# A change to a kernel

A Trainium2 kernel in raw Bass. Each change is traced through the code before it is run; then its result is given, and at the end why.

## The inputs

From the reference program:

~~~python
kernel_name = 'mk_sandwich_d1_jaxref_r4_44d4f3'
~~~

The reference program's inputs, by name, type and shape:

~~~text
L0_attn_hidden_states: float32 [2, 1024, 512]
L0_attn_Wq: float32 [512, 512]
L0_attn_bq: float32 [512]
L0_attn_Wk: float32 [512, 512]
L0_attn_bk: float32 [512]
L0_attn_Wv: float32 [512, 512]
L0_attn_bv: float32 [512]
L0_ffn_Wg: float32 [512, 8]
L0_ffn_W1: float32 [8, 512, 704]
L0_ffn_W3: float32 [8, 512, 704]
L0_ffn_W2: float32 [8, 704, 512]
L0_ffn_sw1: float32 [512, 704]
L0_ffn_sw3: float32 [512, 704]
L0_ffn_sw2: float32 [704, 512]
~~~

## The kernel

This version passes the check below. Parts that the changes do not touch are left out, as marked.

~~~python
from contextlib import ExitStack
import concourse.bass as bass
from concourse import mybir
ALU = mybir.AluOpType
ACT = mybir.ActivationFunctionType
AXX = mybir.AxisListType.X
F32 = mybir.dt.float32
F32R = mybir.dt.float32r
BF16 = mybir.dt.bfloat16
U32 = mybir.dt.uint32
P = 128
T = 2048
SEQ = 1024
D = 512
HEADS = 16
HD = 32
NB = 8
E = 8
H = 704
CAP = 256
TOP = 62
EPS = 1e-5
# ... lines 23 to 28 stand in the diff
class Slot:
    def __init__(self, sem):
        self.sem, self.count = sem, 0
    def next(self):
        self.count += 16
        return Mark(self.sem, self.count)
class Ring:
    def __init__(self, bufs, slots=None, first=()):
        self.bufs, self.n = bufs, -1
        self.busy = [list(first) for _ in bufs]
        self.slots = slots
    def take(self):
        self.n += 1
        i = self.n % len(self.bufs)
        free, self.busy[i] = self.busy[i], []
        return i, self.bufs[i], free
class Queues:
    def __init__(self, sems):
        self.q = {e: [] for e in ("pe", "dve", "act", "pool", "sp")}
        self.sem = sems
        self.count = {e: 0 for e in sems}
    def do(self, e, fn, after=(), mark=True):
        inc = None
        out = None
        if mark:
            self.count[e] += 1
            inc = (self.sem[e], 1)
            out = Mark(self.sem[e], self.count[e])
        self.q[e].append((tuple(after), fn, inc))
        return out
    def dma(self, e, slot, fn, after=()):
        m = slot.next()
        self.q[e].append((tuple(after), fn, (slot.sem, 16)))
        return m
    def emit(self, e, eng):
        reached = {}
        for after, fn, inc in self.q[e]:
            need = {}
            for m in after:
                if m is not None and m.count > need.get(id(m.sem), (0, None))[0]:
# ... lines 69 to 74 left out
            if inc is not None:
                ins.then_inc(inc[0], inc[1])
def sandwich(nc, x, wq, bq, wk, bk, wv, bv, wg, w1, w3, w2, s1, s3, s2, out):
    xf = x.rearrange("b t d -> (b t) d")
# ... lines 79 to 85 stand in the diff
    shd = nc.dram_tensor("scr_sh", (T, D), F32, kind="Internal").ap()
    xdd = nc.dram_tensor("scr_xd", (E * CAP, D), F32, kind="Internal").ap()
    h2d = nc.dram_tensor("scr_h2", (T // 2, D), F32, kind="Internal").ap()
    oed = nc.dram_tensor("scr_oe", (E * CAP, D), F32, kind="Internal").ap()
    qrows = qtok.rearrange("t (h d) -> (t h) d", d=HD)
    crows = ctxd.rearrange("t (h d) -> (t h) d", d=HD)
    with ExitStack() as top:
        sems = {e: top.enter_context(nc.semaphore(f"s_{e}")) for e in ("pe", "dve", "act", "pool")}
        Q = Queues(sems)
        do, dma = Q.do, Q.dma
        names = iter(range(1000))
        def slot():
# ... lines 98 to 105 stand in the diff
            if e == "act":
                return do(e, lambda g: g.activation(dst, src, ACT.Copy), after)
            return do(e, lambda g: g.tensor_copy(dst, src), after)
        def tt(dst, a, b, op, after, e="dve"):
            return do(e, lambda g: g.tensor_tensor(dst, a, b, op), after)
        def ts(dst, a, s1_, s2_, op0, op1, after, e="dve"):
            if op1 is None:
                return do(e, lambda g: g.tensor_scalar(dst, a, s1_, None, op0), after)
            return do(e, lambda g: g.tensor_scalar(dst, a, s1_, s2_, op0, op1), after)
        def act(dst, src, fn, after, **kw):
            return do("act", lambda g: g.activation(dst, src, fn, **kw), after)
        def red(dst, src, op, after):
            return do("dve", lambda g: g.tensor_reduce(dst, src, AXX, op), after)
        def mm(ps, a, b, start, stop, after=(), mark=False):
            return do("pe", lambda g: g.matmul(ps, a, b, start=start, stop=stop, skip_group_check=True),
                      after, mark=mark)
        def tr(ps, a, idn, after=(), mark=False):
            return do("pe", lambda g: g.transpose(ps, a, idn), after, mark=mark)
        def split(hi, lo, src, e_hi, after):
            a = copy(e_hi, hi, src, after)
# ... lines 126 to 132 stand in the diff
        wghl = sb(top, "wghl", [P, 4, 2, E], F32R)
        wt8 = sb(top, "wt8", [P, E])
        e256 = sb(top, "e256", [P, E])
        mhalf = sb(top, "mhalf", [P, 1])
        FG = sb(top, "FG", [P, 16], U32)
        GK = sb(top, "GK", [P, 16])
        GC = sb(top, "GC", [P, 16, HD])
# ... lines 140 to 144 left out
        STC = Ring([sb(top, f"STC{i}", [P, 16]) for i in range(4)])
        early = ExitStack()
        tri = sb(early, "tri", [P, P])
        sel = sb(early, "sel", [P, 4, 16])
        bqk = sb(early, "bqk", [P, 2, 4])
# ... lines 150 to 158 stand in the diff
        k0 = do("pool", lambda g: g.memset(mhalf[:, :], -0.5))
        m_half = k0
# ... lines 161 to 168 stand in the diff
        k0 = do("pool", lambda g: g.affine_select(out=sel[:, :, :], in_=sel[:, :, :], compare_op=ALU.is_ge, fill=0.0,
                                                  base=0, pattern=[[128, 4], [-32, 16]], channel_multiplier=1), [k0])
        m_sel = do("pool", lambda g: g.affine_select(out=sel[:, :, :], in_=sel[:, :, :], compare_op=ALU.is_ge,
                                                     fill=0.0, base=31, pattern=[[-128, 4], [32, 16]],
                                                     channel_multiplier=-1), [k0])
        for i in range(E):
            do("pool", lambda g, i=i: g.memset(wt8[:, i:i + 1], float(E - i)))
            m_e = do("pool", lambda g, i=i: g.memset(e256[:, i:i + 1], float(CAP * i)))
        m_cst = m_e
        NRM = [sb(early, f"NRM{b}", [16, SEQ]) for b in range(2)]
        TV = [sb(early, f"TV{b}", [16, 64]) for b in range(2)]
        TI = [sb(early, f"TI{b}", [16, 64], U32) for b in range(2)]
        IDF = [sb(early, f"IDF{b}", [16, 64]) for b in range(2)]
        FD = [sb(early, f"FD{b}", [16, 2, 64]) for b in range(2)]
        FS = [sb(early, f"FS{b}", [16, 2, 64]) for b in range(2)]
# ... lines 184 to 191 stand in the diff
        def load_bias():
            dma("sp", cs, lambda g: g.dma_start(bqk[:, 0, :], bq.rearrange("(c p) -> p c", p=P),
                                                allow_slow_non_contiguous=True))
            dma("sp", cs, lambda g: g.dma_start(bqk[:, 1, :], bk.rearrange("(c p) -> p c", p=P),
# ... lines 196 to 203 left out
        def product3(ps, lh, ll, rh, rl, start, stop, after=(), mark=False):
# ... lines 205 to 208 left out
        fence = []
# ... lines 210 to 232 left out
        QS = Ring(QS0, [slot() for _ in QS0])
        KS = Ring(KS0, [slot() for _ in KS0])
        VS = Ring(VS0, [slot() for _ in VS0])
        m_ig = {}
        gs_slots = [slot() for _ in range(4)]
        gm, m_gt = [], {}
# ... lines 239 to 245 left out
        heads, vq = {}, {}
        def load_head(n, after=()):
# ... lines 248 to 251 left out
            ki, kb, kfree = KS.take()
            for part, l in enumerate((0, 1, 1)):
                mq = dma("sp", QS.slots[qi], lambda g, part=part, l=l: g.dma_start(
                    f(qb[32 * part:32 * part + 32, :]), qd[l, rows, toks]), qfree + list(after))
            for part, l in enumerate((0, 1, 0)):
                mk = dma("sp", KS.slots[ki], lambda g, part=part, l=l: g.dma_start(
                    f(kb[32 * part:32 * part + 32, :]), kd[l, rows, toks]), kfree + list(after))
            heads[n] = dict(qi=qi, q=qb, ki=ki, k=kb, mq=mq, mk=mk)
        def load_v(m, after=()):
            b, q4 = divmod(m, 4)
# ... lines 262 to 279 stand in the diff
            zt = r2[:, 4, :]
            WH = sb(st, "WH", [P, 4, 3 * D], F32R)
            WL = sb(st, "WL", [P, 4, 3 * D], F32R)
            wraw = Ring([rb[:, :, i * D:(i + 1) * D] for i in range(2)], [slot(), slot()])
            stt = Ring([sb(st, f"stt{i}", [P, 16]) for i in range(4)])
            hn = Ring([CXB[1], CXB[2], sb(st, "hn", [P, D])])
# ... lines 286 to 291 stand in the diff
            pj = Ring(banks[0:4])
            tp = Ring([banks[4], banks[5]])
            ps_n = wide[:, 0:512]
            qtp = Ring([wide[:, 512:1024]])
            xload = []
            def load_x(t):
                i, b, free = xr.take()
# ... lines 299 to 364 left out
            def proj_group(g4):
# ... lines 366 to 443 left out
                for j in range(4):
                    pi, pb, pfree = pj.take()
                    for k in range(4):
                        m_p = product3(pb[:, :], HTb[:, 0, k, j * P:(j + 1) * P], HTb[:, 1, k, j * P:(j + 1) * P],
                                       WH[:, k, 2 * D:3 * D], WL[:, k, 2 * D:3 * D], k == 0, k == 3,
# ... lines 449 to 467 stand in the diff
            def topk_round(b, r):
                N_, V_, I_ = NRM[b], TV[b], TI[b]
                prev = [tk[b]["m"]] if r else list(m_nrm[2 * b:2 * b + 2])
                v8 = V_[:, 8 * r:8 * r + 8]
                i8 = I_[:, 8 * r:8 * r + 8]
                a = do("dve", lambda g: g.max(v8, N_[:, :]), prev)
                b_ = do("dve", lambda g: g.max_index(i8, v8, N_[:, :]), [a])
                if r < 7:
                    b_ = do("dve", lambda g: g.match_replace(N_[:, :], v8, N_[:, :], -1.0), [a, b_])
                tk[b]["m"] = b_
# ... lines 478 to 542 left out
        def h_x1(t):
# ... lines 544 to 549 left out
            m_s = dma("sp", x1_slots[t % 4], lambda g: g.dma_start(x1d[t * P:(t + 1) * P, :], xb[:, :]),
# ... lines 551 to 554 left out
        def h_mean2(t):
            d = hs[t]
            d["m_r"] = norm_scale(loads[t][4][:, :], d["sb"], [d["m_x1"]])
        with ExitStack() as st:
# ... lines 559 to 592 stand in the diff
                a2 = copy("dve", GS[:, :, 64:96], G[:, r, :], [])
                a3 = tt(GS[:, :, 0:32], G[:, r, :], f(GS[:, :, 32:64]), ALU.subtract, [a1])
                wi, wb, wfree = W_.take()
                for k in range(8):
                    m_t = tr(wb[0:96, k * P:(k + 1) * P], f(GS[:, k, :]), ident[:, :],
                             [a2, a3] + wfree + begun, mark=(k == 7))
                gs_busy[:] = [m_t]
                m_gt[b] = copy("act", GT[:, r, :].rearrange("p r (z t) -> p r z t", z=3)[:, :, 0:3:2, :],
                               wb[0:96, :].rearrange("p (r z t) -> p r z t", r=8, z=2), [m_t] + begun)
# ... lines 602 to 845 stand in the diff
                for i in (2 * m, 2 * m + 1):
                    b, g = divmod(i, 8)
                    sc.append(dma("pool", sc_slots[i % 2], lambda e, b=b, g=g, i=i: e.indirect_dma_start(
                        out=crows, out_offset=bass.IndirectOffsetOnAxis(ap=ISC[:, b, g:g + 1], axis=0),
                        in_=GC[:, i, :], in_offset=None,
                        bounds_check=T * HEADS - 1, oob_is_err=False),
# ... lines 852 to 904 stand in the diff
        early.close()
        with ExitStack() as st:
            XT = Ring([sb(st, f"XT{i}", [P, 2, 4, 512], F32R) for i in range(2)])
            XL = Ring([sb(st, f"XL{i}", [P, 4, P]) for i in range(2)])
# ... lines 909 to 914 left out
            HH = sb(st, "HH", [P, 2, 6, 512], F32R)
            h2s = [slot() for _ in range(2)]
            SIL = Ring([sb(st, f"SIL{i}", [P, 512]) for i in range(2)], first=fence_ct)
# ... lines 918 to 993 left out
                def take(t, di, ps, m_p):
                    oi, ob, of = OUTR.take()
                    m_o = copy("act", ob[:, :], ps, [m_p] + of)
                    DN.busy[di].append(m_o)
                    dst = dst_of(t)
                    m_st = dma("sp", OUTR.slots[oi], lambda g: g.dma_start(dst, ob[:, :]), [m_o])
                    OUTR.busy[oi].append(m_st)
                    marks.append(m_st)
# ... lines 1002 to 1279 left out
                    def take(t, di, ps, m_p):
                        k_(t, di, ps, m_p)
                        if q == 0:
                            work()
# ... lines 1284 to 1290 left out
                    def take(t, di, ps, m_p):
                        combine(4 * g + t, ps, [m_p], lambda a: DN.busy[di].append(a))
                        if t % 2 == 1:
                            conclude(4 * g + t - 1)
                            conclude(4 * g + t)
                        if t < 2:
                            fetch(4 * g + t + 2, False)
                    down(4, hr, take)
        every = finals + stores + qkstore + qtstore + vstore + x1_marks + scat + m_sh + m_oe + h2_marks \
# ... lines 1300 to 1317 left out
def Q_last(Q, e):
    return Mark(Q.sem[e], Q.count[e])
# ... lines 1320 to 1333 left out
    for i, (shape, dtype) in enumerate(_OUTS):
# ... lines 1335 to 1340 left out
~~~

## The check

Each version is built for the chip and then run in the instruction-level simulator with its race detector on. The run must end, and the outputs must be finite and agree with the reference within bounds. A version can fail by a data race, a semaphore race, a deadlock, NaN or inf, wrong values, a read of memory that it has not written, or a refusal by the build. The simulator fills memory that was never written with NaN and refuses most reads of bytes that still belong to an earlier tile. The race detector takes semaphore waits and drains, with what follows from them, as order. Queue order serves between TensorE's matmuls and transposes, except in the row-tile case below; on another engine it does not order a compute instruction's write after an earlier compute instruction's read, whatever the distance. It also counts as data races, when nothing orders them, two engines on one PSUM bank and 32-partition quadrant, reads included; two matmuls from different row tiles of one tiling mode into one bank and quadrant; and two Pool instructions in which different Q7 cores both read or both write the same 16 partitions, the cores being counted from each operand's start partition. A wait on an engine's compute instruction covers its earlier compute instructions. Most reads of SBUF or PSUM bytes last written under another tensor's name are refused, padding included.

## Change 1, to the kernel above

~~~diff
--- before.py
+++ after.py
@@ -23,6 +23,7 @@
 SCALE = HD ** -0.5
 FAR = 4096.0
 FAR_ROW = 1048576.0
+VW = HD + 2
 class Mark:
     def __init__(self, sem, count):
         self.sem, self.count = sem, count
@@ -79,7 +80,7 @@
     outf = out.rearrange("b t d -> (b t) d")
     qd = nc.dram_tensor("scr_q", (2, D, T), F32, kind="Internal").ap()
     kd = nc.dram_tensor("scr_k", (2, D, T), F32, kind="Internal").ap()
-    vd = nc.dram_tensor("scr_v", (T, 2 * D), F32, kind="Internal").ap()
+    vd = nc.dram_tensor("scr_v", (T, HEADS * VW), F32, kind="Internal").ap()
     qtok = nc.dram_tensor("scr_qtok", (T, D), F32, kind="Internal").ap()
     ctxd = nc.dram_tensor("scr_ctx", (T, D), F32, kind="Internal").ap()
     x1d = nc.dram_tensor("scr_x1", (T, D), F32, kind="Internal").ap()
@@ -98,8 +99,10 @@
             return Slot(top.enter_context(nc.semaphore(f"d{next(names)}")))
         def sb(stack, name, shape, dt=F32):
             return stack.enter_context(nc.sbuf_tensor(name, shape, dt))
-        banks = [top.enter_context(nc.psum_tensor(f"bank{i}", [P, 512], F32)) for i in range(6)]
+        banks = [top.enter_context(nc.psum_tensor(f"bank{i}", [P, 512], F32)) for i in range(4)]
         wide = top.enter_context(nc.psum_tensor("wide", [P, 1024], F32))
+        wide2 = top.enter_context(nc.psum_tensor("wide2", [P, 1024], F32))
+        banks += [wide2[:, 0:512], wide2[:, 512:1024]]
         def f(ap):
             return ap.bitcast(F32)
         def copy(e, dst, src, after):
@@ -126,7 +129,6 @@
             b = tt(lo, src, f(hi), ALU.subtract, list(after) + [a])
             return [a, b]
         ident = sb(top, "ident", [P, P])
-        swap = sb(top, "swap", [P, P])
         trib = sb(top, "trib", [P, P], BF16)
         onesb = sb(top, "onesb", [P, P], BF16)
         wgs = sb(top, "wgs", [P, 4, E])
@@ -150,9 +152,9 @@
         bvb = sb(early, "bvb", [P, D])
         IG = sb(early, "IG", [P, 2, 8], U32)
         G = sb(early, "G", [P, 16, HD])
-        QS0 = [sb(early, f"QSe{i}", [96, SEQ], F32R) for i in range(2)]
-        KS0 = [sb(early, f"KSe{i}", [96, SEQ], F32R) for i in range(2)]
-        VS0 = [sb(early, "VSe", [P, 9, 2, 192], F32R)]
+        QS0 = [sb(early, f"QSe{i}", [97, SEQ], F32R) for i in range(2)]
+        KS0 = [sb(early, f"KSe{i}", [97, SEQ], F32R) for i in range(2)]
+        VS0 = [sb(early, "VSe", [P, 9, 4 * VW])]
         k0 = do("pool", lambda g: g.memset(ident[:, :], 0.0))
         m_id = do("pool", lambda g: g.affine_select(out=ident[:, :], in_=ident[:, :], compare_op=ALU.not_equal,
                                                     fill=1.0, base=0, pattern=[[-1, P]], channel_multiplier=1), [k0])
@@ -161,8 +163,6 @@
         k0 = do("pool", lambda g: g.memset(tri[:, :], 1.0))
         k0 = do("pool", lambda g: g.affine_select(out=tri[:, :], in_=tri[:, :], compare_op=ALU.is_ge,
                                                   fill=0.0, base=0, pattern=[[1, P]], channel_multiplier=-1), [k0])
-        do("pool", lambda g: g.tensor_copy(swap[:, 0:64], ident[:, 64:128]), [m_id])
-        m_swap = do("pool", lambda g: g.tensor_copy(swap[:, 64:128], ident[:, 0:64]), [m_id])
         m_tri = do("pool", lambda g: g.tensor_copy(trib[:, :], tri[:, :]), [k0])
         m_ones = do("pool", lambda g: g.memset(onesb[:, :], 1.0))
         k0 = do("pool", lambda g: g.memset(sel[:, :, :], 1.0))
@@ -184,8 +184,13 @@
         EQ = [sb(early, f"EQ{b}", [16, 2, 64]) for b in range(2)]
         RC = sb(early, "RC", [16, 2])
         zs = slot()
+        m_krow, k0 = [], m_cst
+        for b in KS0:
+            k0 = do("pool", lambda g, b=b: g.memset(f(b[96:97, :]), -1.0), [k0])
+            m_krow.append(k0)
+        m_kfirst = k0
         m_rc = do("pool", lambda g: g.iota(RC[:, :], [[SEQ * HEADS, 2]], base=0, channel_multiplier=1,
-                                           allow_small_or_imprecise_dtypes=True))
+                                           allow_small_or_imprecise_dtypes=True), [m_kfirst])
         cs = slot()
         m_bias = Mark(cs.sem, 64)
         m_wg = []
@@ -262,18 +267,12 @@
             vi, vb, vfree = VS.take()
             t0 = b * SEQ
             fr = vfree + list(after)
+            cols = slice(q4 * 4 * VW, (q4 + 1) * 4 * VW)
             s = VS.slots[vi]
-            def part(r, j, rows):
-                for a in range(2):
-                    v = f(vb[0:r, j, a, 64:192])
-                    w_ = vd[t0 + rows.start:t0 + rows.stop, q4 * 256 + a * 128:q4 * 256 + a * 128 + 128]
-                    if r == 128:
-                        w_ = w_.rearrange("(j p) c -> p j c", p=P)
-                    m = dma("sp", s, lambda g, v=v, w_=w_: g.dma_start(v, w_), fr)
-                return m
-            part(64, 0, slice(0, 64))
-            part(128, slice(1, 8), slice(64, 960))
-            mv = part(64, 8, slice(960, 1024))
+            dma("sp", s, lambda g: g.dma_start(vb[0:64, 0, :], vd[t0:t0 + 64, cols]), fr)
+            dma("sp", s, lambda g: g.dma_start(
+                vb[:, 1:8, :], vd[t0 + 64:t0 + 960, cols].rearrange("(j p) c -> p j c", p=P)), fr)
+            mv = dma("sp", s, lambda g: g.dma_start(vb[64:128, 8, :], vd[t0 + 960:t0 + SEQ, cols]), fr)
             vq[m] = dict(i=vi, v=vb, m=mv)
         with ExitStack() as st:
             xr = Ring([r2[:, i, :] for i in range(4)], [slot() for _ in range(4)])
@@ -286,6 +285,9 @@
             HT = Ring([sb(st, f"HT{i}", [P, 2, 4, 512], F32R) for i in range(2)])
             q32 = Ring(XXB[0:4])
             kv32 = Ring([XXB[4], CXB[0]])
+            vtr = Ring([sb(st, f"vt{i}", [P, HEADS, VW]) for i in range(2)], [slot(), slot()])
+            for b in vtr.bufs:
+                m_vone = do("pool", lambda g, b=b: g.memset(b[:, :, HD:VW], 1.0))
             hl = Ring([sb(st, f"hl{i}", [P, 2, 512], F32R) for i in range(4)], [slot() for _ in range(4)])
             sqr = Ring([sb(st, f"sq{i}", [P, 512]) for i in range(2)])
             qtr = Ring([sb(st, f"qt{i}", [P, 512]) for i in range(2)], [slot(), slot()])
@@ -449,19 +451,15 @@
                                        pfree + ready + m_w[2, 3], mark=(k == 3))
                     while late:
                         late.pop(0)()
-                    i32, vb, vfree = kv32.take()
-                    m_v = tt(vb[:, :], pb[:, :], bvb[:, :], ALU.add, [m_p, m_bias] + vfree)
+                    vi, vb, vfree = vtr.take()
+                    m_v = tt(vb[:, :, 0:HD], pb[:, :].rearrange("p (h d) -> p h d", d=HD),
+                             bvb[:, :].rearrange("p (h d) -> p h d", d=HD), ALU.add, [m_p, m_bias] + vfree)
                     pj.busy[pi].append(m_v)
                     topk_step(12 * g4 + 8 + j)
-                    li, lb, lfree = hl.take()
-                    l4 = lb[:, :, :].rearrange("p a b -> p (a b)").rearrange("p (h l d) -> p h l d", l=2, d=HD)
-                    s = split(l4[:, :, 0, :], l4[:, :, 1, :], vb[:, :].rearrange("p (h d) -> p h d", d=HD), "act",
-                              [m_v] + lfree)
-                    kv32.busy[i32] += s
                     dst = vd[tok + j * P:tok + (j + 1) * P, :]
-                    m_s = dma("sp", hl.slots[li], lambda g, dst=dst, lb=lb: g.dma_start(
-                        dst, f(lb[:, :, :]).rearrange("p l t -> p (l t)")), s)
-                    hl.busy[li].append(m_s)
+                    m_s = dma("sp", vtr.slots[vi], lambda g, dst=dst, vb=vb: g.dma_start(
+                        dst, vb[:, :, :].rearrange("p h d -> p (h d)")), [m_v, m_vone])
+                    vtr.busy[vi].append(m_s)
                     vstore.append(m_s)
                 HT.busy[hti].append(m_p)
             tk = [{} for _ in range(2)]
@@ -559,34 +557,31 @@
             def ring(name, n, shape, dt=F32, slots=False, first=fence_ps):
                 return Ring([sb(st, f"{name}{i}", shape, dt) for i in range(n)],
                             [slot() for _ in range(n)] if slots else None, first=first)
-            for r, shape in ((QS, [96, SEQ]), (KS, [96, SEQ]), (VS, [P, 9, 2, 192])):
-                for i in range(len(r.bufs), 2 if r is VS else 4):
-                    r.bufs.append(sb(st, f"late{next(names)}", shape, F32R))
+            for r, shape, n, dt in ((QS, [97, SEQ], 6, F32R), (KS, [97, SEQ], 6, F32R), (VS, [P, 9, 4 * VW], 2, F32)):
+                for i in range(len(r.bufs), n):
+                    r.bufs.append(sb(st, f"late{next(names)}", shape, dt))
                     r.busy.append(list(fence))
                     r.slots.append(slot())
-            PT = ring("PT", 4, [P, 2, 6, P], F32R)
-            PTG = ring("PTG", 3, [P, 2, 512], F32R)
-            PP = ring("PP", 4, [P, 2, 256])
-            ST = ring("ST", 6, [P, 4, 2, 2])
-            OS = ring("OS", 2, [P, 256])
-            OT = ring("OT", 2, [P, 4, HD])
+            row_slots = [slot() for _ in QS.bufs]
+            PT = ring("PT", 4, [P, 512])
+            PTG = ring("PTG", 3, [P, 512])
+            MX = ring("MX", 4, [P, NB])
+            MR = ring("MR", 4, [NB, P], F32R)
+            RS = ring("RS", 2, [P, NB])
             PG = ring("PG", 1, [P, SEQ], first=fence)
             SG = ring("SG", 2, [P, 4], first=fence)
             GS = sb(st, "GS", [P, 8, 96], F32R)
             GT = sb(st, "GT", [96, 16, 192], F32R)
-            CT = ring("CT", 8, [P, 2, P], slots=True, first=fence)
-            S_ = Ring(banks[0:2], first=fence_ps)
-            T_ = Ring(banks[2:4], first=fence_ps)
-            O_ = Ring(banks[4:6], first=fence_ps)
-            W_ = Ring([wide], first=fence_ps)
+            CT = ring("CT", 2, [P, NB, P], slots=True, first=fence)
+            W_ = Ring([wide, wide2], first=fence_ps)
+            ST_ = Ring(banks[0:2], first=fence_ps)
+            O_ = Ring(banks[2:4], first=fence_ps)
             begun = fence
-            for b in PT.bufs:
-                m_z = do("pool", lambda g, b=b: g.memset(f(b[:, :, 1, :]), 0.0), fence_ps)
-                m_z = do("pool", lambda g, b=b: g.memset(f(b[:, :, 4, :]), 0.0), fence_ps)
-            for b in VS.bufs:
-                m_z = do("pool", lambda g, b=b: g.memset(f(b[:, :, :, 0:64]), 0.0), begun)
-            m_zpt = m_z
-            m_zgt = do("pool", lambda g: g.memset(f(GT[:, :, 64:128]), 0.0), fence)
+            m_krows = {i: m for i, m in enumerate(m_krow)}
+            for i in range(len(m_krow), len(KS.bufs)):
+                m_k = do("pool", lambda g, b=KS.bufs[i]: g.memset(f(b[96:97, :]), -1.0), begun + [Q_last(Q, "pool")])
+                m_krows[i] = m_k
+            m_zgt = do("pool", lambda g: g.memset(f(GT[:, :, 64:128]), 0.0), fence + [m_k])
             def stack_q(b):
                 r = slice(8 * b, 8 * b + 8)
                 a1 = copy("dve", GS[:, :, 32:64], G[:, r, :], gm[8 * b + 4:8 * b + 8] + begun + gs_busy)
@@ -602,244 +597,169 @@
                 W_.busy[wi].append(m_gt[b])
             gs_busy = []
             ct, ctx_stored, gp = {}, {}, {}
-            pairs = {}
-            def no(self):
-                pass
-            class Local:
-                def __init__(self, i, p, s):
-                    self.i, self.p, self.s = i, p, s
-                    self.n = 2 * i + s
-                def scores(self):
-                    n, p, s = self.n, self.p, self.s
-                    hd = heads[n]
-                    self.si, sbk, sfree = S_.take()
-                    if s == 0:
-                        sti, stb, stfree = ST.take()
-                        pairs[self.i, p] = dict(sti=sti, st=stb, stfree=stfree)
-                    self.g = pairs[self.i, p]
-                    stb, stfree = self.g["st"], self.g["stfree"]
-                    for a in range(2):
-                        i = 2 * p + a
-                        lo, hi = max(0, 128 * i - 64), min(SEQ, 128 * i + 192)
-                        c0 = a * 256 + (64 if i == 0 else 0)
-                        m_s = mm(sbk[:, c0:c0 + hi - lo], hd["q"][:, i * P:(i + 1) * P], hd["k"][:, lo:hi],
-                                 True, True, [hd["mq"], hd["mk"]] + sfree, mark=(a == 1))
-                    self.v = sbk[:, :].rearrange("p (a c) -> p a c", a=2)
-                    self.rng = [(64, 256) if p == 0 and a == 0 else (0, 192) if p == 3 and a == 1 else (0, 256)
-                                for a in range(2)]
-                    if p in (0, 3):
-                        for a in range(2):
-                            l, r = self.rng[a]
-                            m_x = red(stb[:, 0, a, s:s + 1], self.v[:, a, l:r], ALU.max, [m_s] + stfree)
-                    else:
-                        m_x = red(stb[:, 0, :, s], self.v, ALU.max, [m_s] + stfree)
-                    self.m_b = ts(stb[:, 1, :, s], stb[:, 0, :, s], -SCALE, None, ALU.mult, None, [m_x])
-                    if p == 3:
-                        QS.busy[hd["qi"]].append(m_s)
-                        KS.busy[hd["ki"]].append(m_s)
-                def exps(self):
-                    stb = self.g["st"]
-                    s = self.s
-                    self.pi, self.P, pfree = PP.take()
-                    for a in range(2):
-                        l, r = self.rng[a]
-                        self.m_e = act(self.P[:, a, l:r], self.v[:, a, l:r], ACT.Exp, [self.m_b] + pfree,
-                                       bias=stb[:, 1, a, s:s + 1], scale=SCALE, accum_out=stb[:, 2, a, s:s + 1])
-                    S_.busy[self.si].append(self.m_e)
-                def turn(self):
-                    p = self.p
-                    self.ti, tb, tfree = T_.take()
-                    self.pti, self.pt, ptfree = PT.take()
-                    self.rows = []
-                    for a in range(2):
-                        for half in range(2):
-                            l = half * 128
-                            r = l + 128
-                            if p == 0 and a == 0 and half == 0:
-                                l = 64
-                            if p == 3 and a == 1 and half == 1:
-                                r = 192
-                            k = 2 * a + half
-                            self.rows.append(r - l)
-                            m_t = tr(tb[0:r - l, k * P:(k + 1) * P], self.P[:, a, l:r], ident[:, :],
-                                     [self.m_e] + tfree, mark=(k == 3))
-                    PP.busy[self.pi].append(m_t)
-                    if p == 0:
-                        parts = [(64, 0, 1), (128, 1, 3), (128, 3, 4)]
-                    elif p == 3:
-                        parts = [(128, 0, 1), (128, 1, 3), (64, 3, 4)]
-                    else:
-                        parts = [(128, 0, 4)]
-                    self.parts = []
-                    for rows, k0, k1 in parts:
-                        src = tb[0:rows, k0 * P:k1 * P]
-                        dst = []
-                        for l in range(2):
-                            if k1 - k0 == 4:
-                                d = self.pt[0:rows, l, :, :].rearrange("p (a h) q -> p a h q", a=2)[:, :, 0:3:2, :]
-                            else:
-                                n = (0, 2, 3, 5)[k0]
-                                d = self.pt[0:rows, l, n:n + k1 - k0, :]
-                            dst.append(d)
-                        src = src.rearrange("p (a h q) -> p a h q", a=2, h=2) if k1 - k0 == 4 \
-                            else src.rearrange("p (k q) -> p k q", q=P)
-                        self.parts.append((src, dst[0], dst[1]))
-                    self.m_hi = turn_hi(self.parts, [m_t, m_zpt] + ptfree)
-                def rest(self):
-                    m_lo = turn_lo(self.parts, self.m_hi)
-                    T_.busy[self.ti].append(m_lo)
-                    self.m_pt = [self.m_hi, m_lo]
-                def values(self):
-                    n, p, s, g_ = self.n, self.p, self.s, self.g
-                    V = vq[n // 4]
-                    j = n % 4
-                    if s == 0:
-                        g_["oi"], g_["o"], g_["ofree"] = O_.take()
-                    ob = g_["o"]
-                    for t in (1, 0, 2):
-                        rows = self.rows[(0, 1, 3)[t]]
-                        for l in range(2):
-                            first = t == 1 and l == 0
-                            c0 = 128 * s
-                            c1 = c0 + 128 - 64 * s - 32 * l
-                            w = V["v"][0:rows, 2 * p + t, j // 2, c0:c1]
-                            m_o = mm(ob[0:c1 - c0, 0:256], w,
-                                     self.pt[0:rows, l, 2 * t:2 * t + 2, :], first and s == 0,
-                                     s == 1 and t == 2 and l == 1,
-                                     self.m_pt + [V["m"], m_zpt] + g_["ofree"], mark=(t == 2 and l == 1))
-                    PT.busy[self.pti].append(m_o)
-                    if s == 0:
-                        return
-                    self.oi, self.os, fr = OS.take()
-                    self.m_c = copy("act", self.os[:, :], ob[:, 0:256], [m_o] + fr)
-                def finish(self):
-                    if self.s == 0:
-                        return
-                    i, p, g_ = self.i, self.p, self.g
-                    stb, ob = g_["st"], g_["o"]
-                    for a in range(2):
-                        m_t = tr(ob[:, 256 + a * P:256 + (a + 1) * P], self.os[:, a * P:(a + 1) * P], swap[:, :],
-                                 [self.m_c, m_swap], mark=(a == 1))
-                    OS.busy[self.oi].append(m_t)
-                    m_r = do("dve", lambda g: g.reciprocal(stb[:, 3, :, :], stb[:, 2, :, :]), [self.m_e])
-                    oi, ot, otfree = OT.take()
-                    m_a = red(ot[:, :, :], ob[:, 256:512].rearrange("p (k v d) -> p k d v", v=2, d=HD), ALU.add,
-                              [m_t] + otfree)
-                    O_.busy[g_["oi"]].append(m_a)
-                    b, i8 = divmod(i, 8)
-                    if i % 2 == 0:
-                        ct[p] = CT.take()
-                    ci, cb, cfree = ct[p]
-                    c0 = 64 * (i % 2)
-                    m_f = tt(cb[:, :, c0:c0 + 64].rearrange("p a (s d) -> p a s d", s=2),
-                             ot[:, :, :].rearrange("p (a s) d -> p a s d", a=2),
-                             stb[:, 3, :, :].unsqueeze(3).broadcast_to([P, 2, 2, HD]), ALU.mult,
-                             [m_a, m_r] + cfree, e="pool")
-                    OT.busy[oi].append(m_f)
-                    ST.busy[g_["sti"]].append(m_f)
-                    if i % 2 == 1:
-                        r0 = b * SEQ + 256 * p
-                        h0 = (i8 // 2) * P
-                        m = dma("sp", CT.slots[ci], lambda g: g.dma_start(
-                            ctxd[r0:r0 + 256, h0:h0 + P].rearrange("(a p) c -> p a c", p=P), cb[:, :, :]), [m_f])
-                        CT.busy[ci].append(m)
-                        ctx_stored.setdefault(i // 2, []).append(m)
-            def turn_hi(parts, after):
-                for src, hi, lo in parts:
-                    a = copy("act", hi, src, after)
-                return a
-            def turn_lo(parts, m_hi):
-                for src, hi, lo in parts:
-                    b = tt(lo, src, f(hi), ALU.subtract, [m_hi])
-                return b
-            class GlobalScores:
-                def __init__(self, i):
-                    self.i = i
-                def scores(self):
-                    i = self.i
-                    self.wi, wb, wfree = W_.take()
-                    self.wb = wb
-                    pgi, pg, pgfree = PG.take()
-                    sgi, sg, sgfree = SG.take()
-                    gp[i] = dict(pgi=pgi, pg=pg, free=pgfree + sgfree, sgi=sgi, sg=sg)
-                    for c in range(2):
-                        for s in range(2):
-                            hd = heads[2 * i + s]
-                            m_s = mm(wb[:, c * 512:(c + 1) * 512], GT[:, i, 64 * s:64 * s + 128],
-                                     hd["k"][:, c * 512:(c + 1) * 512], s == 0, s == 1,
-                                     [hd["mk"], m_gt[i // 8], m_zgt] + wfree, mark=(c == 1))
-                            if c == 1:
-                                KS.busy[hd["ki"]].append(m_s)
-                    m_x = red(sg[:, 0:1], wb[:, :], ALU.max, [m_s] + gp[i]["free"])
-                    self.m_b = ts(sg[:, 1:2], sg[:, 0:1], -SCALE, None, ALU.mult, None, [m_x])
-                def exps(self):
-                    g_ = gp[self.i]
-                    sg = g_["sg"]
-                    g_["m_e"] = act(g_["pg"][:, :], self.wb[:, :], ACT.Exp, [self.m_b] + g_["free"],
-                                    bias=sg[:, 1:2], scale=SCALE, accum_out=sg[:, 2:3])
-                    W_.busy[self.wi].append(g_["m_e"])
-                turn = rest = values = finish = no
-            class GlobalValues:
-                def __init__(self, i, r):
-                    self.i, self.r = i, r
-                    self.tiles = [[0, 1, 2, 3], [4, 5, 6, 7], [8]][r]
-                scores = exps = no
-                def turn(self):
-                    g_ = gp[self.i]
-                    self.ti, tb, tfree = T_.take()
-                    self.pti, self.pt, ptfree = PTG.take()
-                    for k, t in enumerate(self.tiles):
-                        lo, hi = max(0, 128 * t - 64), min(SEQ, 128 * t + 64)
-                        m_t = tr(tb[0:hi - lo, k * P:(k + 1) * P], g_["pg"][:, lo:hi], ident[:, :],
-                                 [g_["m_e"]] + tfree, mark=(t == self.tiles[-1]))
-                    self.parts = [(tb[0:rows, l:r], self.pt[0:rows, 0, l:r], self.pt[0:rows, 1, l:r])
-                                  for rows, l, r in ([(64, 0, 128), (128, 128, 512)], [(128, 0, 512)],
-                                                     [(64, 0, 128)])[self.r]]
-                    if self.r == 2:
-                        PG.busy[g_["pgi"]].append(m_t)
-                    self.m_hi = turn_hi(self.parts, [m_t] + ptfree)
-                rest = Local.rest
-                def values(self):
-                    i, r = self.i, self.r
-                    g_ = gp[i]
-                    V = vq[i // 2]
-                    ofree = []
-                    if r == 0:
-                        g_["wi"], g_["w"], ofree = W_.take()
-                    w = g_["w"]
-                    for k, t in enumerate(self.tiles):
-                        rows = 64 if t in (0, 8) else 128
-                        m_o = mm(w[:, 0:256].rearrange("p (l q) -> p l q", l=2), V["v"][0:rows, t, i % 2, 64:192],
-                                 self.pt[0:rows, :, k * P:(k + 1) * P], t == 0, t == 8,
-                                 self.m_pt + [V["m"]] + ofree, mark=(k == len(self.tiles) - 1))
-                    PTG.busy[self.pti].append(m_o)
-                    if r < 2:
-                        return
-                    if i % 2 == 1:
-                        VS.busy[V["i"]].append(m_o)
-                    self.oi, self.os, fr = OS.take()
-                    os = self.os
-                    m_c = copy("act", os[:, 0:128], w[:, 128:256], [m_o] + fr)
-                    self.m_a = tt(os[:, 128:256], w[:, 0:128], os[:, 0:128], ALU.add, [m_c])
-                def finish(self):
-                    if self.r < 2:
-                        return
-                    i = self.i
-                    g_ = gp[i]
-                    w, sg = g_["w"], g_["sg"]
-                    m_t = tr(w[:, 512:640], self.os[:, 128:256], ident[:, :], [self.m_a], mark=True)
-                    OS.busy[self.oi].append(m_t)
-                    m_r = do("dve", lambda g: g.reciprocal(sg[:, 3:4], sg[:, 2:3]), [g_["m_e"]])
+            def row_max(n, u):
+                hd = heads[n]
+                wi, wb, wfree = W_.take()
+                if u == 0:
+                    hd["mi"], hd["mx"], hd["mfree"] = MX.take()
+                mx, mfree = hd["mx"], hd["mfree"]
+                for a in range(4):
+                    i = 4 * u + a
+                    lo, hi = max(0, 128 * i - 64), min(SEQ, 128 * i + 192)
+                    c0 = a * 256 + (64 if i == 0 else 0)
+                    m_s = mm(wb[:, c0:c0 + hi - lo], hd["q"][0:96, i * P:(i + 1) * P], hd["k"][0:96, lo:hi],
+                             True, True, [hd["mq"], hd["mk"]] + wfree, mark=(a == 3))
+                if u == 0:
+                    a1 = red(mx[:, 0:1], wb[:, 64:256], ALU.max, [m_s] + mfree)
+                    a2 = red(mx[:, 1:4], wb[:, 256:1024].rearrange("p (a c) -> p a c", a=3), ALU.max, [m_s])
+                else:
+                    a1 = red(mx[:, 4:7], wb[:, 0:768].rearrange("p (a c) -> p a c", a=3), ALU.max, [m_s])
+                    a2 = red(mx[:, 7:8], wb[:, 768:960], ALU.max, [m_s])
+                W_.busy[wi].append(a2)
+                hd["m_mx"] = a2
+            def row_shift(n):
+                hd = heads[n]
+                ti, tb, tfree = ST_.take()
+                m_t = tr(tb[0:NB, 0:P], hd["mx"][:, :], ident[:, :], [hd["m_mx"]] + tfree, mark=True)
+                MX.busy[hd["mi"]].append(m_t)
+                ri, rw, rfree = MR.take()
+                m_c = copy("act", rw[:, :], tb[0:NB, 0:P], [m_t] + rfree)
+                ST_.busy[ti].append(m_c)
+                qb = hd["q"]
+                hd["m_row"] = dma("sp", Rows[hd["qi"]], lambda g: g.dma_start(
+                    f(qb[96:97, :]).rearrange("o (b q) -> o b q", q=P), f(rw[:, :])), [m_c])
+                MR.busy[ri].append(hd["m_row"])
+            Rows = row_slots
+            def local_scores(n, c):
+                hd = heads[n]
+                si, sbk, sfree = ST_.take()
+                q, k = hd["q"], hd["k"]
+                after = [hd["mq"], hd["mk"], hd["m_row"], m_krows[hd["ki"]]] + sfree
+                if c < 3:
+                    parts = [(2 * c + 1, 0, 256), (2 * c + 2, 256, 512)]
+                else:
+                    parts = [(7, 0, 256), (0, 256, 384), (8, 384, 512)]
+                for t, c0, c1 in parts:
+                    k0 = 0 if t == 0 else SEQ - P if t == 8 else 128 * t - 64
+                    q0 = 0 if t == 0 else 128 * (t - 1)
+                    m_s = mm(sbk[:, c0:c1], k[0:97, k0:k0 + P], q[0:97, q0:q0 + c1 - c0], True, True, after,
+                             mark=(c1 == 512))
+                if c == 3:
+                    QS.busy[hd["qi"]].append(m_s)
+                    KS.busy[hd["ki"]].append(m_s)
+                pi, pt, pfree = PT.take()
+                m_e = act(pt[:, :], sbk[:, :], ACT.Exp, [m_s] + pfree, scale=SCALE)
+                ST_.busy[si].append(m_e)
+                hd["pt", c] = (pi, pt, m_e)
+            def local_values(n, c):
+                hd = heads[n]
+                V = vq[n // 4]
+                v0 = (n % 4) * VW
+                pi, pt, m_e = hd["pt", c]
+                if c == 0:
+                    hd["oi"], hd["o"], hd["ofree"] = O_.take()
+                ob = hd["o"]
+                after = [m_e, V["m"]] + hd["ofree"]
+                def add(i, t, rows, c0, first=False, mark=False):
+                    return mm(ob[:, i * VW:i * VW + HD + 1], pt[rows, c0:c0 + P], V["v"][rows, t, v0:v0 + HD + 1],
+                              first, mark, after, mark=mark)
+                every = slice(0, P)
+                if c < 3:
+                    add(2 * c, 2 * c + 1, every, 0, first=(c == 0))
+                    add(2 * c + 1, 2 * c + 1, every, 128)
+                    add(2 * c + 1, 2 * c + 2, every, 256)
+                    m_o = add(2 * c + 2, 2 * c + 2, every, 384, mark=True)
+                else:
+                    add(6, 7, every, 0)
+                    add(7, 7, every, 128)
+                    add(0, 0, slice(0, 64), 256)
+                    m_o = add(7, 8, slice(64, P), 384, mark=True)
+                PT.busy[pi].append(m_o)
+                if c == 3:
+                    hd["m_o"] = m_o
+            def local_finish(n):
+                hd = heads[n]
+                m, j = divmod(n, 4)
+                ob = hd["o"][:, 0:NB * VW].rearrange("p (a c) -> p a c", c=VW)
+                if j == 0:
+                    ct[m] = CT.take()
+                ci, cb, cfree = ct[m]
+                ri, rs, rfree = RS.take()
+                m_r = do("dve", lambda g: g.reciprocal(rs[:, :], ob[:, :, HD]), [hd["m_o"]] + rfree)
+                m_f = tt(cb[:, :, j * HD:(j + 1) * HD], ob[:, :, 0:HD],
+                         rs[:, :].unsqueeze(2).broadcast_to([P, NB, HD]), ALU.mult, [m_r] + cfree)
+                RS.busy[ri].append(m_f)
+                O_.busy[hd["oi"]].append(m_f)
+                if j == 3:
+                    b, q4 = divmod(m, 4)
+                    mk = dma("sp", CT.slots[ci], lambda g: g.dma_start(
+                        ctxd[b * SEQ:(b + 1) * SEQ, q4 * P:(q4 + 1) * P].rearrange("(a p) c -> p a c", p=P),
+                        cb[:, :, :]), [m_f])
+                    CT.busy[ci].append(mk)
+                    ctx_stored[m] = [mk]
+            def global_scores(i):
+                wi, wb, wfree = W_.take()
+                pgi, pg, pgfree = PG.take()
+                sgi, sg, sgfree = SG.take()
+                g_ = gp[i] = dict(pgi=pgi, pg=pg, sgi=sgi, sg=sg)
+                for c in range(2):
                     for s in range(2):
-                        rw = slice(64 * s, 64 * s + 64)
-                        m_a = red(GC[rw, i, :], w[rw, 512 + 64 * s:576 + 64 * s].rearrange("p (v d) -> p d v", v=2),
-                                  ALU.add, [m_t])
-                    W_.busy[g_["wi"]].append(m_a)
-                    m_f = ts(GC[:, i, :], GC[:, i, :], sg[:, 3:4], None, ALU.mult, None, [m_a, m_r])
-                    SG.busy[g_["sgi"]].append(m_f)
-                    g_["m_f"] = m_f
-                    if i % 2 == 1 and i > 1:
-                        scatter_rows(i // 2 - 1)
+                        hd = heads[2 * i + s]
+                        m_s = mm(wb[:, c * 512:(c + 1) * 512], GT[:, i, 64 * s:64 * s + 128],
+                                 hd["k"][0:96, c * 512:(c + 1) * 512], s == 0, s == 1,
+                                 [hd["mk"], m_gt[i // 8], m_zgt] + wfree, mark=(c == 1))
+                        if c == 1:
+                            KS.busy[hd["ki"]].append(m_s)
+                m_x = red(sg[:, 0:1], wb[:, :], ALU.max, [m_s] + sgfree)
+                m_b = ts(sg[:, 1:2], sg[:, 0:1], -SCALE, None, ALU.mult, None, [m_x])
+                g_["wi"], g_["w"], g_["m_b"], g_["pgfree"] = wi, wb, m_b, pgfree
+            def global_exp(i):
+                g_ = gp[i]
+                g_["m_e"] = act(g_["pg"][:, :], g_["w"][:, :], ACT.Exp, [g_["m_b"]] + g_["pgfree"],
+                                bias=g_["sg"][:, 1:2], scale=SCALE)
+                W_.busy[g_["wi"]].append(g_["m_e"])
+            TILES = ([0, 1, 2, 3], [4, 5, 6, 7], [8])
+            def global_turn(i, r):
+                g_ = gp[i]
+                ti, tb, tfree = ST_.take()
+                pi, pt, pfree = PTG.take()
+                n = len(TILES[r])
+                for k, t in enumerate(TILES[r]):
+                    k0 = 0 if t == 0 else SEQ - P if t == 8 else 128 * t - 64
+                    m_t = tr(tb[:, k * P:(k + 1) * P], g_["pg"][:, k0:k0 + P], ident[:, :],
+                             [g_["m_e"]] + tfree, mark=(k == n - 1))
+                if r == 2:
+                    PG.busy[g_["pgi"]].append(m_t)
+                m_c = copy("act", pt[:, 0:n * P], tb[:, 0:n * P], [m_t] + pfree)
+                ST_.busy[ti].append(m_c)
+                g_["pt", r] = (pi, pt, m_c)
+            def global_values(i, r):
+                g_ = gp[i]
+                V = vq[i // 2]
+                v0 = (i % 2) * 2 * VW
+                pi, pt, m_c = g_["pt", r]
+                w = heads[2 * i + 1]["o"][:, NB * VW:NB * VW + 2 * VW]
+                for k, t in enumerate(TILES[r]):
+                    rows = slice(0, 64) if t == 0 else slice(64, P) if t == 8 else slice(0, P)
+                    m_o = mm(w, pt[rows, k * P:(k + 1) * P], V["v"][rows, t, v0:v0 + 2 * VW], False, t == 8,
+                             [m_c, V["m"]], mark=(k == len(TILES[r]) - 1))
+                PTG.busy[pi].append(m_o)
+                g_["m_o"] = m_o
+                if r == 2 and i % 2 == 1:
+                    VS.busy[V["i"]].append(m_o)
+            def global_finish(i):
+                g_ = gp[i]
+                sg = g_["sg"]
+                w = heads[2 * i + 1]["o"][:, NB * VW:NB * VW + 2 * VW]
+                for s in range(2):
+                    rw = slice(64 * s, 64 * s + 64)
+                    c0 = s * VW
+                    m_r = do("dve", lambda g, rw=rw, c0=c0: g.reciprocal(sg[rw, 2:3], w[rw, c0 + HD:c0 + HD + 1]),
+                             [g_["m_o"]])
+                    m_f = ts(GC[rw, i, :], w[rw, c0:c0 + HD], sg[rw, 2:3], None, ALU.mult, None, [m_r])
+                SG.busy[g_["sgi"]].append(m_f)
+                O_.busy[heads[2 * i + 1]["oi"]].append(m_f)
+                g_["m_f"] = m_f
             sc_slots = [slot() for _ in range(2)]
             sc = []
             def scatter_rows(m):
@@ -852,53 +772,66 @@
                         ctx_stored[m] + [gp[i]["m_f"], m_ig[b]] + ([sc[i - 2]] if i >= 2 else [])))
                 if m % 4 == 3:
                     ctx_ready[m // 4] = sc[-2:]
-            units, hook = [], {}
-            for i in range(16):
-                hook[len(units)] = i
-                local = [Local(i, p, s) for p in range(4) for s in range(2)]
-                wide_ = [GlobalScores(i)] + [GlobalValues(i, r) for r in range(3)]
-                units += local[0:5] + [wide_[0], local[5], wide_[1], wide_[2], local[6], wide_[3], local[7]]
-            U = len(units)
             def rows_1():
                 wi, wb, wfree = W_.take()
                 W_.busy[wi].append(topk_rows(1, wb, wfree))
                 gather_q(1, begun)
-            chores = {4: lambda: stack_q(0), 28: rows_1, 52: lambda: stack_q(1)}
+            chores = {22: rows_1, 44: lambda: stack_q(1)}
+            for r in range(3, 8):
+                chores[4 * r - 9] = lambda r=r: topk_round(1, r)
             for b in busy13 + busy2:
                 b += begun
-            for u in range(U + 7):
-                if u == 136:
+            load_head(2)
+            load_head(3)
+            for n in range(2):
+                row_max(n, 0)
+                row_max(n, 1)
+                row_shift(n)
+            stack_q(0)
+            def slot_of(g):
+                i, k = divmod(g, 8)
+                if i < 16:
+                    if k == 0 and i < 14:
+                        load_head(2 * i + 4)
+                        load_head(2 * i + 5)
+                    if k == 2 and i % 2 == 0 and i < 14:
+                        load_v(i // 2 + 1)
+                    if k == 7 and 2 <= i < 8:
+                        (load_13 if i < 5 else load_2)(0, (i - 2) % 3)
+                    local_scores(g // 4, k % 4)
+                    if k in (0, 1, 3, 4) and i < 15:
+                        n, u = divmod((0, 1, None, 2, 3)[k], 2)
+                        row_max(2 * i + 2 + n, u)
+                    if k == 2:
+                        global_scores(i)
+                    if k in (3, 6) and i < 15:
+                        row_shift(2 * i + 2 + k // 6)
+                    if k >= 5:
+                        global_turn(i, k - 5)
+                if 0 <= g - 1 < 128:
+                    local_values((g - 1) // 4, (g - 1) % 4)
+                if k >= 6 and i < 16:
+                    global_values(i, k - 6)
+                if k == 0 and i > 0:
+                    global_values(i - 1, 2)
+                if k == 2 and i < 16:
+                    global_exp(i)
+                if k % 4 == 0 and g > 0:
+                    local_finish(g // 4 - 1)
+                if k == 0 and i > 0:
+                    global_finish(i - 1)
+                if k == 2 and i % 2 == 0 and i > 0 and i < 16:
+                    scatter_rows(i // 2 - 1)
+                if g == 76:
                     load_tile(0)
                     load_tile(1)
-                if u < U:
-                    if u in hook:
-                        i = hook[u]
-                        if i < 15:
-                            load_head(2 * i + 2)
-                            load_head(2 * i + 3)
-                    if u % 12 == 10 and 30 < u < 100:
-                        n = u // 12 - 2
-                        (load_13 if n < 3 else load_2)(0, n % 3)
-                    if u % 12 == 6 and (u // 12) % 2 == 0 and u // 24 + 1 < 8:
-                        load_v(u // 24 + 1)
-                    units[u].scores()
-                if u % 4 == 2 and 6 <= u < 26:
-                    topk_round(1, 3 + (u - 6) // 4)
-                if 0 <= u - 5 < U:
-                    units[u - 5].values()
-                if 0 <= u - 6 < U:
-                    units[u - 6].finish()
-                if 0 <= u - 1 < U:
-                    units[u - 1].exps()
-                if 0 <= u - 2 < U:
-                    units[u - 2].turn()
-                if 0 <= u - 3 < U:
-                    units[u - 3].rest()
-                if u >= 140 and u % 4 == 0 and (u - 140) // 4 < 12:
-                    t, what = divmod((u - 140) // 4, 3)
+                if g >= 78 and g % 4 == 0 and (g - 80) // 4 < 12:
+                    t, what = divmod((g - 80) // 4, 3)
                     (h_mean, h_x1, h_mean2)[what](t)
-                if u in chores:
-                    chores[u]()
+                if g in chores:
+                    chores[g]()
+            for g in range(129):
+                slot_of(g)
             scatter_rows(7)
             fence = [gp[15]["m_f"], Q_last(Q, "pe"), Q_last(Q, "act"), Q_last(Q, "dve"), Q_last(Q, "pool")]
             fence_ct = ctx_stored[7]
~~~

### Trace

1. Hunks in order.
 - `VW = HD + 2` = 34; `scr_v` becomes (T, 544).
 - PSUM: four `bank` tensors, `wide`, and `wide2`, with `banks[4:6]` as its halves.
 - `swap` is removed.
 - QS/KS grow to 97 partitions; VS becomes F32 `[P, 9, 136]`.
 - Pool sets row 96 of each KS buffer to -1.0.
 - `load_v` becomes three DMAs, with the last tile at partitions 64:128.
 - `vtr` buffers hold V with two ones columns per head.
 - The attention stage gets rings MX, MR, RS, PT, PTG, CT, W_ (2 wide), ST_ (banks 0, 1) and O_ (banks 2, 3).
 - New functions cover row maximum, shift, local and global work; `slot_of` is the new schedule.

2. PSUM size. Four tensors of 2 KiB plus two of 4 KiB make 16 KiB per partition, which is all eight banks. `O_` holds banks 2 and 3, while `W_` holds the two wide pairs. The rings share no bank.

3. V path. `m_v` writes `vb[:, :, 0:HD]`; Pool writes `vb[:, :, HD:VW]`, columns 32 and 33. The store waits for `[m_v, m_vone]`, and `m_vone` is the later Pool mark, so it covers both buffers. A row is 16*34 = 544 floats, equal to the new `scr_v` row. The reload takes columns q4*136 to q4*136+136. Tile 0 fills rows 0:64 from tokens 0 to 63, tiles 1 to 7 fill 128 rows, and tile 8 fills rows 64:128 from tokens 960 to 1023. Are the unwritten halves read? `local_values` uses `slice(0, 64)` with tile 0 and `slice(64, P)` with tile 8; `global_values` does the same. Only written halves are read.

4. Row maximum. For u=0, block 0 has lo=0, hi=192, c0=64, so it fills 64:256, and `red` reads 64:256. Blocks 1 to 3 fill 256:1024. For u=1, blocks 4 to 6 fill 0:768, and block 7 has lo=832, hi=1024 and fills 768:960. Every column read is written, and no matmul crosses a 512 column boundary.

5. Shift row. The transpose makes `[8, 128]` in an ST_ bank, ACT copies it to `rw`, and a DMA writes q row 96. `local_scores` waits for `hd["m_row"]` and `m_krows[...]`. The product with k row 96 = -1 subtracts the row maximum for that query. Is q row 96 rewritten too early? The row DMA is behind the three loads on the SP queue. Those waited for `qfree`, which is the last score of the head six earlier. SP issues in order, so that wait also holds the row DMA back.

6. QS depth. At i, k=0, heads 2i+4 and 2i+5 load. Six buffers map 2i+4 onto head 2i-2, whose last score is at g=8i-5. No wait cycle follows. For V at i=2, `load_v(2)` needs VS buffer 0, released by `global_values(1, 2)` at g=16; the load comes at g=18, so that mark exists.

7. Accumulation bits. In `local_values`, c=0 issues `add(0, 1, ..., first=True)`, clearing the whole bank on its quadrants. Block 1 and later groups begin without start and overwrite, on disjoint columns i*34. The global output uses columns 272:340 of the odd head's bank. For i=0 the odd head 1 starts its bank at g=5 (g-1=4), and `global_values(0, 0)` comes at g=6, after the clear. The numbers hold.

8. Row tiles in c=3: `add(0, 0, slice(0, 64), 256)` is followed directly by `m_o = add(7, 8, slice(64, P), 384, mark=True)`. Both contract over 64 rows, one at partitions 0:64 and one at 64:128, and both write `ob`, one bank, all four quadrants. Are they ordered by a wait? `after` is `[m_e, V["m"]] + hd["ofree"]`, ACT, DMA and DVE marks only, and the first of the pair has no mark at all. The Trainium skill's PSUM page says two TensorE writes from different row tiles of one tiling mode into one bank and quadrant raise a collision, and the check excepts row tiles from queue order. Nothing separates the pair. This is a conflict on the first head, at g=4. The removed code placed its 64 row tiles at partitions 0 in every case, so it had no such pair.

9. The shared odd bank at a group's end. Take g=8: i=1, k=0. The emitted order is `local_values(1, 3)`, which sets `hd["m_o"]`; then `global_values(0, 2)`, a matmul of tile 8 into `heads[1]["o"][:, 272:340]`; then `local_finish(1)`. The reciprocal waits for `[hd["m_o"]] + rfree`. That mark is the local matmul, earlier in the PE queue than the global one, which waits for its own `m_c`, an ACT copy. Does `rfree` cover it? RS.busy holds an earlier DVE mark, so it does not. VectorE therefore reads bank 3 while TensorE may write another column range of bank 3, in the same quadrants. Different columns do not help: the skill's PSUM page keys collisions by bank and quadrant. Nor does the global matmul wait for the DVE. The pair is unordered in every odd head.

10. `global_finish(0)` itself waits for `g_["m_o"]`, the r=2 matmul, so its own reads are ordered. The next take of bank 3 is at g=13 and waits for both finishing marks in `O_.busy`; that reuse closes.

11. Remaining places. CT has two buffers with a slot each; m=2 waits for the store of m=0. PG has one buffer: `global_exp(i)` waits for the turn r=2 of i-1 through `pgfree`. GC rows are written by DVE for both halves and scattered behind `gp[i]["m_f"]`, the second and later one. Operands are legal: DVE reads one PSUM input in `m_f`, with `rs` in SBUF. Pool touches no PSUM. The SBUF total cannot be formed, since several allocations are left out.

12. Weighing. Steps 8 and 9 are both unordered accesses to one PSUM bank, fixed by the printed wait lists and independent of values. The row tile pair is met first, in head 0's last chunk, and the DVE read against the global matmul follows at g=8. Addressing, coverage and slot counts give no earlier failure. The forecast is a data race report.

Verdict before the run: it fails with a data race (chance of passing: 4 in 100).

### Result

The version failed with a data race.

~~~text
PsumBankConflict: PSUM bank conflict (core 0): PE WRITE(bank2) and the earlier PE WRITE(bank2) both use PSUM bank 2, partitions 0-31, and nothing orders them: the earlier instruction is PE instruction #796 and engine PE is only synchronized with PE instructions through #778. PSUM collision: two Tensor Engine matmuls from different row tiles (stationary operands at SBUF partitions 0 and 64, tiling mode 64x128) write the same PSUM bank quadrant (partitions 0-127 and 0-127) without ordering. The PE array runs different row tiles of one tiling mode concurrently; on trn2 this is NRT error 1004 (PSUM_COLLISION) at 4 or more fp32 columns per matmul and silently wrong sums at 1-2 columns.
Prior Instruction I-6566 :  PE Matmult out=[dt.float32@bank2_set:[[512, 128], [1, 33]]] in=[dt.float32@VSe_set:[[1224, 64], [1, 33]], dt.float32@PT3_set+256:[[512, 64], [1, 128]]] start_tensor_calc=False stop_tensor_calc=False tile_size=(64, 128) tile_position=(0, 0) 
Current Instruction I-6567 :  PE Matmult out=[dt.float32@bank2_set+238:[[512, 128], [1, 33]]] in=[dt.float32@VSe_set+79424:[[1224, 64], [1, 33]], dt.float32@PT3_set+33152:[[512, 64], [1, 128]]] start_tensor_calc=False stop_tensor_calc=True tile_size=(64, 128) tile_position=(64, 0)  update:S[s_pe]++1
~~~

## Trying a fix

Step 8 found it: PE writes I-6566 and I-6567, tile_position (0, 0) and (64, 0), are the adjacent adds of tiles 0 and 8 into bank2. Full 128-row products over zeroed V halves leave one row tile. Step 9's DVE read against `global_values` is mended too.

~~~diff
--- before.py
+++ after.py
@@ -582,4 +582,8 @@
                 m_k = do("pool", lambda g, b=KS.bufs[i]: g.memset(f(b[96:97, :]), -1.0), begun + [Q_last(Q, "pool")])
                 m_krows[i] = m_k
+            for b in VS.bufs:
+                m_k = do("pool", lambda g, b=b: g.memset(b[64:P, 0, :], 0.0), begun + [m_k])
+                m_k = do("pool", lambda g, b=b: g.memset(b[0:64, 8, :], 0.0), [m_k])
+            m_zv = m_k
             m_zgt = do("pool", lambda g: g.memset(f(GT[:, :, 64:128]), 0.0), fence + [m_k])
             def stack_q(b):
@@ -660,5 +664,5 @@
                     hd["oi"], hd["o"], hd["ofree"] = O_.take()
                 ob = hd["o"]
-                after = [m_e, V["m"]] + hd["ofree"]
+                after = [m_e, V["m"], m_zv] + hd["ofree"]
                 def add(i, t, rows, c0, first=False, mark=False):
                     return mm(ob[:, i * VW:i * VW + HD + 1], pt[rows, c0:c0 + P], V["v"][rows, t, v0:v0 + HD + 1],
@@ -673,6 +677,6 @@
                     add(6, 7, every, 0)
                     add(7, 7, every, 128)
-                    add(0, 0, slice(0, 64), 256)
-                    m_o = add(7, 8, slice(64, P), 384, mark=True)
+                    add(0, 0, every, 256)
+                    m_o = add(7, 8, every, 384, mark=True)
                 PT.busy[pi].append(m_o)
                 if c == 3:
@@ -741,9 +745,9 @@
                 w = heads[2 * i + 1]["o"][:, NB * VW:NB * VW + 2 * VW]
                 for k, t in enumerate(TILES[r]):
-                    rows = slice(0, 64) if t == 0 else slice(64, P) if t == 8 else slice(0, P)
-                    m_o = mm(w, pt[rows, k * P:(k + 1) * P], V["v"][rows, t, v0:v0 + 2 * VW], False, t == 8,
-                             [m_c, V["m"]], mark=(k == len(TILES[r]) - 1))
+                    m_o = mm(w, pt[:, k * P:(k + 1) * P], V["v"][:, t, v0:v0 + 2 * VW], False, t == 8,
+                             [m_c, V["m"], m_zv], mark=(k == len(TILES[r]) - 1))
                 PTG.busy[pi].append(m_o)
                 g_["m_o"] = m_o
+                heads[2 * i + 1]["m_o"] = m_o
                 if r == 2 and i % 2 == 1:
                     VS.busy[V["i"]].append(m_o)
~~~

Every value product now contracts 128 rows, so queue order serves; the added rows multiply finite exponentials by zeros, ones columns included. The loads never touch the zeroed halves. The Pool memsets are chained by waits because their start partitions differ and some of them write the same 16 partitions, such as K row 96 and V rows 64:128. Odd heads' `local_finish` now waits for the tile 8 global product, emitted just before it, so no cycle arises. No space is added. A fault hidden later in the new schedule or in left-out lines remains the main risk. Chance of passing: 77 in 100.

The patched version passed the check.

The run confirms that full-row products over zeroed V halves pass; it was not run on a chip. The patch cures the fault. It gives up the half-row products and some overlap: head 0's first value product waits for every V buffer's memsets, and an odd head's reciprocal waits for its tile 8 global product. That last wait mends step 9; no run tested it alone, so it is not proven by one.

## Why change 1 failed

The deciding rule is in the message and on the Trainium skill's PSUM page: queue order does not separate different row tiles of one tiling mode in one bank and quadrant, and disjoint columns do not help. Before the change, the 64-row value products started at partition 0, so they shared one row tile. A chip would be harmed: the page measured error 1004 at four or more fp32 columns, and here there are 33 (this kernel on a chip: not run).

The trace in hindsight. Step 8 decided it: its pair and bank hold, and its g=4 recounts from g-1=3. For head 0 `hd["ofree"]` is `fence_ps`, set in left-out lines, so "ACT, DMA and DVE marks only" cannot be checked there. It was filled before the pair was issued, so it cannot order the second matmul after the first.

Step 9 rests one detail on left-out lines: "RS.busy holds an earlier DVE mark". `RS` has two buffers, so head 1 takes the second for the first time and gets `fence_ps`, whose marks are not printed; the DVE mark of an earlier `local_finish` comes only from head 2 on. Its conclusion that the reciprocal does not wait for the tile 8 global matmul stands for the printed code. The patched version writes the global mark into `heads[2 * i + 1]["m_o"]`, so it lacks this fault. The failing run stopped earlier and does not show it.

Step 11 leaves the SBUF total open; the build producing a simulated run settles that it fits.

To carry over. When matmuls use different row tiles of one tiling mode, such as 64-row operands at partitions 0 and 64, look for two that write the same PSUM bank and quadrant with no wait between; disjoint columns do not separate them. Where two accumulations share a bank and quadrant, check that a VectorE read of one is ordered against the other's matmuls too, whichever of them comes first.
